# A change to a kernel

A Trainium2 kernel in raw Bass. Each change is traced through the code before it is run; then its result is given, and at the end why.

## The inputs

The reference program's inputs, by name, type and shape:

~~~text
x: float32 [8, 1024, 512]
condB_zX: float32 [8]
condB_zY: float32 [8]
condB_zR: float32 [8]
itok_B_0_2: int32 [8]
itok_B_0_7: int32 [8]
itok_B_0_6: int32 [8]
L1_cond_W1: float32 [512, 128]
L1_cond_b1: float32 [128]
L1_cond_v: float32 [128]
L2_cond_weight: float32 [8, 512, 512]
L2_cond_bias: float32 [8, 512]
L3_cond_down_w: float32 [8, 512, 128]
L3_cond_down_b: float32 [8, 128]
L3_cond_up_w: float32 [8, 128, 512]
L3_cond_up_b: float32 [8, 512]
L3_cond_ln_g: float32 [8, 512]
L3_cond_ln_b: float32 [8, 512]
~~~

## The kernel

This version passes the check below. Parts that the changes do not touch are left out, as marked.

~~~python
from contextlib import ExitStack
import numpy as np
import concourse.bass as bass
from concourse import mybir
F32 = mybir.dt.float32
F32R = mybir.dt.float32r
I32 = mybir.dt.int32
ALU = mybir.AluOpType
ACT = mybir.ActivationFunctionType
AX = mybir.AxisListType
P = 128
BIG = -1.0e30
EPS = 1e-5
TABLE = 4
Z_X, Z_Y, CENTRE, MINUS_R = range(TABLE)
def wait_past(eng, sem, count):
    if isinstance(count, int) and count <= 0:
        return
    eng.wait_ge(sem, count)
class Chain:
    def __init__(self, sem, per_batch):
        self.sem, self.per_batch, self.n = sem, per_batch, 0
# ... lines 23 to 30 left out
def build(nc, x, condB_zX, condB_zY, condB_zR, itok_B_0_2, itok_B_0_7, itok_B_0_6,
          L1_W1, L1_b1, L1_v, L2_w, L2_b, L3_dw, L3_db, L3_uw, L3_ub, L3_g, L3_b, out):
    B, S, D = x.shape
    A = L1_W1.shape[1]
    NJ = S // P
    KD = D // P
    NC = NJ // 2
# ... lines 38 to 42 left out
    YB, XB, OB = 3, 2, 4
    EDGE = 32
    with ExitStack() as ctx:
# ... lines 46 to 49 left out
        def sem(name):
            return ctx.enter_context(nc.semaphore(name))
        ident = sb("ident", [P, P])
# ... lines 53 to 57 left out
        raw3 = sb("raw3", [P, 3, B])
        iota_i = sb("iota_i", [P, NJ], I32)
        table = sb("table", [P, TABLE, B])
        xn = sb("xn", [P, NC, 2, D + 2])
        xu = sb("xu", [P, NC, 2, D])
        xd = sb("xd", [P, 2, 2, D])
# ... lines 64 to 80 left out
        wn_wd = sb("wn_wd", [P, KD + 1, D])
        wn = wn_wd[:, 0:KD, :]
        wd = wn_wd[:, KD, :].rearrange("p (k a) -> p k a", a=P)
        w_diagonal = wn_wd[:, :, :].rearrange("p k h -> p (k h)").rearrange("p (k h) -> p k h", h=D + P)[:, :, 0:P]
        wth = sb("wth", [P, KD, D], F32R)
        wtl = sb("wtl", [P, KD, D], F32R)
        vh = sb("vh", [P, KD, P], F32R)
        vl = sb("vl", [P, KD, P], F32R)
        wu = sb("wu", [P, D])
        wuh = sb("wuh", [P, 2, D], F32R)
        wul = sb("wul", [P, 2, D], F32R)
# ... lines 92 to 94 left out
        g_row = sb("g_row", [P, 2, D])
        start_row = sb("start_row", [P, 2, D])
        rest_row = sb("rest_row", [P, 2, D])
        up_row = sb("up_row", [P, D])
        zf = x2f[:, 0, :]
        zh = sb("zh", [P, S], F32R)
        zl = sb("zl", [P, S], F32R)
        x3 = sb("x3", [P, XB, D])
        o_sb = sb("o_sb", [P, OB, D])
# ... lines 104 to 108 left out
        ends = zh[0:2 * EDGE, :].rearrange("p (j m) -> p j m", m=P)
        edge_parts = zl[0:2 * EDGE, 0:D]
# ... lines 111 to 117 left out
        ys = [ps(f"y{i}", D) for i in range(YB)]
        NF = 5
        front_ps = ctx.enter_context(nc.psum_tensor("front_ps", [P, NF, 512], F32))
        pair_a = front_ps[:, 0:2, :].rearrange("p b n -> p (b n)")
        pair_b = front_ps[:, 2:4, :].rearrange("p b n -> p (b n)")
        cbank = front_ps[:, 4, :]
        hidden_ps = (cbank, pair_a[:, 0:512])
        scalars = pair_a[:, 0:3 * B]
# ... lines 126 to 131 stand in the diff
        GROUP_BANK = ((0, 1, 2), (3, 4, 2))
        GROUP_ORDER = (2, 0, 1)
        NG = len(GROUPS)
        off = [0]
        def cols(n):
            off[0] += n
            return small[:, off[0] - n:off[0]]
# ... lines 139 to 153 left out
        rows_taken = sem("rows_taken")
        const_made = sem("const_made")
        table_made = sem("table_made")
# ... lines 157 to 161 left out
        rows_seeded = sem("rows_seeded")
        sides_added = sem("sides_added")
        squared = sem("squared")
        rows_filled = sem("rows_filled")
# ... lines 166 to 183 left out
        x1t_ready = sem("x1t_ready")
# ... lines 185 to 203 left out
        x2h_ready = sem("x2h_ready")
        x2l_ready = sem("x2l_ready")
        wn_ready = sem("wn_ready")
        v_ps = sem("v_ps")
        vh_ready = sem("vh_ready")
        vl_ready = sem("vl_ready")
        bz_ps = sem("bz_ps")
        bz_ready = sem("bz_ready")
        wt_ps = sem("wt_ps")
        wth_ready = sem("wth_ready")
        wtl_ready = sem("wtl_ready")
        wuh_ready = sem("wuh_ready")
        wul_ready = sem("wul_ready")
        g_loaded = [sem(f"g_loaded{q}") for q in range(2)]
        z_ps = sem("z_ps")
        zf_ready = sem("zf_ready")
        zl_ready = sem("zl_ready")
        y_ps = sem("y_ps")
        y_seeded = sem("y_seeded")
        x3_ready = sem("x3_ready")
# ... lines 224 to 233 left out
        dve_setup = sem("dve_setup")
        pool_own = sem("pool_own")
        x_loaded = [sem(f"x_loaded{c}") for c in range(NC)]
        above_loaded = [sem(f"above_loaded{c}") for c in range(NC)]
        below_added = [sem(f"below_added{c}") for c in range(NC)]
        base_stored = [sem(f"base_stored{i}") for i in range(XB)]
        stored = [sem(f"stored{i}") for i in range(OB)]
        LAST, FIRST_LAST = B - 1, 2
        CONST_DMAS, SCALAR_DMAS, EDGE_DMAS, CONST_MADE = 3, 3, 4, 3
        ABOVE_DMAS = [4] + [1] * (NC - 1)
        BELOW_DMAS = [1] * (NC - 1) + [4]
        def bank(b, t):
            return ys[(NJ * b + t) % YB]
        def half(h):
            return slice(h * HALF, (h + 1) * HALF)
        def blk(j):
            return slice(j * P, (j + 1) * P)
        def run(opening, first, steady, last):
            opening()
            first()
            for b in range(B - 2):
                steady(b, b + 1, b + 2, 1 - b % 2)
            steady(B - 2, B - 1, None, 1)
# ... lines 257 to 261 left out
        def _(sp):
            def col(a):
                return a.rearrange("(p o) -> p o", o=1)
            def load_first(c):
                r0 = c * 2 * P
                sp.dma_start(xn[:, c, :, 1:D + 1], x[0:1, r0:r0 + 2 * P, :].rearrange(
                    "b (j p) d -> p (b j) d", p=P)).then_inc(x_loaded[c], 16)
            def load_constants():
                sp.dma_start(w1[:, :, :], L1_W1.rearrange("(k p) a -> p k a", p=P)).then_inc(const_in, 16)
                sp.dma_start(b1_col[:, :], col(L1_b1)).then_inc(const_in, 16)
                sp.dma_start(v_col[:, :], col(L1_v)).then_inc(const_in, 16)
            def load_above(n, c):
                r0, size = c * 2 * P, 2 * P
                if n > 1:
                    sp.wait_ge(l0_done, NC * (n - 1) + c + 1)
                def get(dst, lo, hi):
# ... lines 278 to 282 left out
                    sp.dma_start(dst, src).then_inc(above_loaded[c], 16)
# ... lines 284 to 290 left out
            def load_own(n, c):
                r0 = c * 2 * P
                sp.wait_ge(l0_done, NC * (n - 1) + c + 1)
                sp.dma_start(xn[:, c, :, 1:D + 1], x[bass.ds(n, 1), r0:r0 + 2 * P, :].rearrange(
                    "b (j p) d -> p (b j) d", p=P)).then_inc(x_loaded[c], 16)
            def token(tok, n, count):
                return sp.value_load(tok.rearrange("(o b) -> o b", o=1)[:, bass.ds(n, 1)],
                                     min_val=0, max_val=count - 1)
# ... lines 299 to 304 stand in the diff
                    sp.dma_start(dst, a[bass.ds(token_value, 1), :].to_broadcast([P, D])).then_inc(row_loaded, 16)
                wait_past(sp, start_ready, n)
                wait_past(sp, rest_ready, n)
                fetch(up_row[:, :], L3_ub, profile)
                wait_past(sp, y_seeded, NJ * (n - 1))
                fetch(start_row[:, n % 2, :], L2_b, subject)
                wait_past(sp, x3_ready, NJ * (n - 1))
                fetch(rest_row[:, n % 2, :], L3_b, profile)
                wait_past(sp, wul_ready, n)
                sp.dma_start(wu[:, :], L3_uw[bass.ds(profile, 1), :, :].rearrange("s p h -> p (s h)")
# ... lines 315 to 321 stand in the diff
                sp.dma_start(wd, L3_dw[bass.ds(profile, 1), :, :].rearrange(
                    "s (k p) h -> p (s k) h", p=P)).then_inc(wt_loaded, 16)
                sp.dma_start(b_col[:, :], L2_b[bass.ds(subject, 1), :].rearrange(
                    "s (k p) -> p (s k)", p=P), allow_slow_non_contiguous=True).then_inc(wt_loaded, 16)
                wait_past(sp, bz_ready, n)
                sp.dma_start(bd_col[:, :], L3_db[bass.ds(profile, 1), :].rearrange("s p -> p s")
                             ).then_inc(wt_loaded, 16)
            def load_scale(n):
                profile = tokens[n][1]
                wait_past(sp, y_free, NJ * (n - 1))
                sp.dma_start(g_row[:, n % 2, :], L3_g[bass.ds(profile, 1), :].to_broadcast([P, D])
                             ).then_inc(g_loaded[n % 2], 16)
            def load_mask(n):
                kind = tokens[n][2]
                sp.wait_ge(const_made, 2)
                wait_past(sp, al_ready, n)
                sp.dma_start(mask[:, :], masks[:, bass.ds(kind, 1), :].rearrange("p o m -> p (o m)")
                             ).then_inc(mask_loaded, 16)
            def load_next(m, c):
                if m + 1 < B:
                    load_above(m + 1, c)
                    load_own(m + 1, c)
            def opening():
# ... lines 345 to 351 left out
                load_tokens(0)
# ... lines 353 to 362 left out
                load_tokens(1)
            def first():
                load_rows(1)
                load_scale(1)
                load_next(1, 0)
                load_mask(1)
                load_linear(1)
# ... lines 370 to 376 stand in the diff
                    load_scale(m)
                    load_next(m, 0)
                    load_mask(m)
                    load_linear(m)
# ... lines 381 to 388 stand in the diff
        @block.gpsimd
        def _(pool):
            own = [0]
            def link(ins):
                own[0] += 1
                ins.then_inc(pool_own, 1)
                pool.wait_ge(pool_own, own[0])
            def diagonals():
                link(pool.memset(strip, 0.0))
# ... lines 398 to 400 left out
                for part in range(2):
                    for side in range(2):
                        column = ends_f[:, :, side * (P - 1)]
                        ins = pool.affine_select(
                            out=column, in_=column, compare_op=ALU.not_equal, fill=1.0,
                            base=-EDGE * part - side * NJ, pattern=[[-1, NJ]], channel_multiplier=1)
                        if part + side < 2:
                            link(ins)
                ins.then_inc(ends_made, 1)
                pool.wait_ge(ends_made, 1)
                link(pool.memset(ident[:, :], 0.0))
                pool.affine_select(out=ident[:, :], in_=ident[:, :], compare_op=ALU.not_equal, fill=1.0,
                                   base=0, pattern=[[-1, P]], channel_multiplier=1).then_inc(const_made, 1)
            def constants():
                link(pool.memset(masks[:, :, :], 0.0))
                for kind, (op, sign) in enumerate(((ALU.is_ge, 1), (ALU.is_ge, -1), (ALU.not_equal, 1))):
                    own_block = masks[:, kind, 0:P]
                    link(pool.affine_select(out=own_block, in_=own_block, compare_op=op, fill=BIG,
                                            base=0, pattern=[[-sign, P]], channel_multiplier=sign))
                for kind, (op, sign) in enumerate(((ALU.is_gt, 1), (ALU.is_gt, -1), (ALU.not_equal, 1))):
                    pairs = masks[:, kind, P:P + NB].rearrange("p (a b) -> p a b", b=NJ)
                    link(pool.affine_select(out=pairs, in_=pairs, compare_op=op, fill=BIG, base=0,
                                            pattern=[[sign, NJ], [-sign, NJ]], channel_multiplier=0))
                count = [masks[:, kind, P + NB:MASK] for kind in range(3)]
                link(pool.iota(iota_i[:, :], pattern=[[P, NJ]], base=1, channel_multiplier=1))
                link(pool.tensor_copy(count[0], iota_i[:, :]))
                link(pool.tensor_scalar(count[1], count[0], -1.0, float(S + 1), ALU.mult, ALU.add))
                pool.memset(count[2], float(S - 1)).then_inc(const_made, 1)
                pool.memset(minus_half[:, :], -0.5).then_inc(const_made, 1)
            def add_below(m, c):
# ... lines 431 to 439 left out
                if c == NC - 1:
# ... lines 441 to 446 left out
            def left_and_right(m, c):
                pool.wait_ge(halo, NC * m + c + 1)
                wait_past(pool, l0_done, NC * m + c - 1)
                pool.tensor_tensor(xd[:, c % 2, :, :], xn[:, c, :, 0:D], xn[:, c, :, 2:D + 2],
# ... lines 451 to 455 left out
            def rest_difference(n):
                pool.wait_ge(row_loaded, 48 * n + 48)
                row = rest_row[:, n % 2, :]
                pool.tensor_tensor(row, row, up_row[:, :], ALU.subtract).then_inc(rest_ready, 1)
# ... lines 460 to 464 left out
            def finish(b, t):
                pool.wait_ge(scaled, NJ * b + t + 1)
                pool.wait_ge(base_stored[t % XB], 16 * (NJ // XB * b + t // XB) + 32)
                pool.dma_start(out[bass.ds(b, 1), blk(t), :].rearrange("b p d -> p (b d)"),
                               o_sb[:, t % OB, :], accum_op=ALU.add).then_inc(stored[t % OB], 16)
            def rest_up(n, q):
                pool.wait_ge(wuh_ready, n + 1)
                pool.tensor_tensor(wul[:, q, :], wu[:, :], wuh[:, q, :].bitcast(F32),
                                   ALU.subtract).then_inc(wul_ready, 1)
            def rest_x2(n, q, k):
                pool.wait_ge(x2h_ready, KD * n + k + 1)
                pool.wait_ge(x2s, NG * (KD * n + k + 1))
                pool.tensor_tensor(x2l[q][:, k, :], x2f[:, k % 2, :], x2h[q][:, k, :].bitcast(F32),
                                   ALU.subtract).then_inc(x2l_ready, 1)
# ... lines 479 to 553 left out
        def _(pe):
            mm = pe.matmul
            def split_product(dst, parts, first, last):
                for q, (lhs, rhs) in enumerate(parts):
                    ins = mm(dst, lhs, rhs, start=first and q == 0, stop=last and q == len(parts) - 1,
                             skip_group_check=True)
                return ins
            def transpose_x1(n, q, c):
# ... lines 562 to 568 stand in the diff
                    for j in range(2):
                        ins = pe.transpose(pair[:, k * 2 * P + j * P:k * 2 * P + (j + 1) * P],
                                           x1[q][:, k, 2 * c + j, :], ident[:, :])
                ins.then_inc(xt_ps, 1)
            def fill(bank):
                pe.wait_ge(edges_clear, 1)
                mm(bank, filler[:, 0:P], filler, start=True, stop=True).then_inc(rows_filled, 1)
            def keep_warm():
                pe.wait_ge(edges_clear, 1)
                mm(pair_b[:, 0:512], filler[:, 0:P], filler, start=True, stop=True)
            def spread_scalars():
                pe.wait_ge(scalars_in, 16 * SCALAR_DMAS)
# ... lines 581 to 591 stand in the diff
                mm(row_ps[t], ends[:, t, :], edge_parts, start=False, stop=True, skip_group_check=True
                   ).then_inc(rows_summed, 1)
            def score_hidden(n, q, h):
                pe.wait_ge(x1t_ready, NC * n + 2 * h + 2)
                if n == 0:
                    pe.wait_ge(const_in, 16 * CONST_DMAS)
# ... lines 598 to 604 stand in the diff
                ins.then_inc(h_ps, 1)
            def spread_scores(n, h):
                pe.wait_ge(th_ready, 2 * n + h + 1)
                pe.wait_ge(x1t_ready, NC * n + 3)
                mm(pair_b[:, half(h)], v_col[:, 0:1].to_broadcast([P, P]), th[:, half(h)], start=True, stop=True
                   ).then_inc(sc_ps, 1)
            def scores_by_row(n):
                pe.wait_ge(th_ready, 2 * n + 2)
                for j in range(NJ):
                    ins = mm(SN[:, j:j + 1], th[:, blk(j)], v_col[:, :], start=True, stop=True)
                ins.then_inc(sn_ps, 1)
            def down_through_w(n):
                pe.wait_ge(wn_ready, n + 1)
                pe.wait_ge(th_ready, 2 * n + 2)
                for hb in range(KD):
                    for ob in range(KD):
                        ins = mm(pair_a[:, blk(hb)], wn[:, ob, blk(hb)], wd[:, ob, :],
                                 start=ob == 0, stop=ob == KD - 1)
                ins.then_inc(v_ps, 1)
                for ob in range(KD):
                    ins = mm(BZ, wd[:, ob, :], b_col[:, ob:ob + 1], start=ob == 0, stop=ob == KD - 1)
                ins.then_inc(bz_ps, 1)
            def block_sums(n):
# ... lines 628 to 630 left out
                mm(ZG, ones[:, :], E_ROW, start=True, stop=True).then_inc(g_ps, 1)
            def transpose_w(n, part):
                if part == 0:
                    pe.wait_ge(x2s, KD * NG * (n + 1))
                for hb in W_PARTS[part]:
                    if hb == 3:
                        pe.wait_ge(zf_ready, 4 * n + 4)
                    for ob in range(KD):
# ... lines 639 to 644 stand in the diff
                pe.wait_ge(vl_ready, n + 1)
                pe.wait_ge(bz_ready, n + 1)
                for j in range(4 * h, 4 * h + 4):
                    ins = pe.transpose(pair_a[:, blk(j)], pn[:, blk(j)], ident[:, :])
                ins.then_inc(pt_ps, 1)
            def transpose_alpha(n):
                pe.wait_ge(al_ready, n + 1)
                pe.wait_ge(sb_read, 2 * n + 2)
                for j in range(NJ):
                    ins = pe.transpose(pair_b[:, blk(j)], AL[:, j:j + 1].to_broadcast([P, P]), ident[:, :])
                ins.then_inc(al_ps, 1)
            def pool_blocks(n, q, k, groups):
                for g in groups:
# ... lines 658 to 667 left out
                    for j in range(j0, j1):
                        o = (j - j0) * (P + 1)
                        ins = mm(front_ps[:, GROUP_BANK[k % 2][g], o:o + P + 1], x1[q][:, k, j, :],
# ... lines 671 to 679 left out
                            pe.wait_ge(x2l_ready, KD * n + k + 1)
                        ins = split_product(pair_a[:, half(h)], (
                            (vh[:, k, :], x2h[q][:, k, half(h)]), (vl[:, k, :], x2h[q][:, k, half(h)]),
                            (vh[:, k, :], x2l[q][:, k, half(h)])), k == 0, k == KD - 1)
                    if k == KD - 1:
                        ins.then_inc(z_ps, 1)
            def linear(b, q, t):
# ... lines 687 to 694 stand in the diff
                ins.then_inc(y_ps, 1)
            def adapter_up(b, q, t):
                y = bank(b, t)
                pe.wait_ge(x3_ready, NJ * b + t + 1)
                if t == 0:
                    pe.wait_ge(wul_ready, b + 1)
                if t % (NJ // 2) == 0:
                    pe.wait_ge(zl_ready, 2 * b + t // (NJ // 2) + 1)
                ins = split_product(y[:, :], (
                    (zh[:, blk(t)], wuh[:, q, :]), (zh[:, blk(t)], wul[:, q, :]),
                    (zl[:, blk(t)], wuh[:, q, :])), False, True)
                ins.then_inc(u_ps, 1)
            def opening():
                keep_warm()
                fill(ys[0][:, :])
                spread_scalars()
                keep_warm()
# ... lines 712 to 727 stand in the diff
                score_hidden(0, 0, 1)
# ... lines 729 to 736 stand in the diff
                transpose_alpha(0)
                pool_blocks(0, 0, 0, (1,))
                pool_blocks(0, 0, 0, (0,))
                pool_blocks(0, 0, 0, (2,))
                pool_blocks(0, 0, 1, (0, 1))
                pool_blocks(0, 0, 1, (2,))
                pool_blocks(0, 0, 2, (0, 1))
                pool_blocks(0, 0, 2, (2,))
# ... lines 745 to 753 stand in the diff
                linear(0, 0, 1)
                adapter_up(0, 0, 0)
                transpose_x1(1, 1, 2)
                transpose_x1(1, 1, 3)
                score_hidden(1, 1, 0)
                score_hidden(1, 1, 1)
                spread_scores(1, 0)
# ... lines 761 to 831 left out
        def _(act):
            def copy(dst, src):
                return act.activation(dst, src, ACT.Identity)
            def reflect(m, c):
                act.wait_ge(x_loaded[c], 16 * m + 16)
                copy(xn[:, c, :, 0:D + 2:D + 1], xn[:, c, :, 2:D:D - 3]).then_inc(halo, 1)
# ... lines 838 to 850 left out
            def scale_edges():
                act.wait_ge(table_made, 1)
                act.wait_ge(edges_in, 16 * EDGE_DMAS)
                zy = table[0:EDGE, Z_Y, 0:1]
                act.activation(edges_y, edges, ACT.Identity, scale=zy).then_inc(edges_scaled, 1)
                act.activation(edge_parts[0:EDGE, :], edges, ACT.Identity, scale=zy).then_inc(edges_split, 1)
            def square(c):
                act.wait_ge(x_loaded[c], 16)
                wait_past(act, l0_done, c - 1)
                act.activation(square0[:, c % 2, :, :], xn[:, c, :, 1:D + 1], ACT.Square).then_inc(squared, 1)
            def seed_rows(c):
                act.wait_ge(sides_added, c + 1)
                act.wait_ge(rows_filled, min(2 * c + 2, 4))
                wait_past(act, l0_done, c - 1)
                for j in range(2):
                    act.activation(row_ps[2 * c + j], xd[:, c % 2, j, :], ACT.Identity,
                                   scale=scalar(Z_X, 0)).then_inc(rows_seeded, 1)
            def centre(m, c):
                act.wait_ge(around, NC * (m - 1) + c + 1)
                act.activation(xd[:, c % 2, :, :], xn[:, c, :, 1:D + 1], ACT.Identity,
                               bias=scalar(CENTRE, m), scale=scalar(MINUS_R, m)
                               ).then_inc(c_done, 1)
            def keep_x1t(n, q, c):
                act.wait_ge(xt_ps, NC * n + c + 1)
                wait_past(act, y_ps, NJ * (n - 2) + 2 * c + 2)
                pair = (pair_b, pair_a)[c % 2]
                copy(x1t[q][:, :, c * 2 * P:(c + 1) * 2 * P],
                     pair[:, :].rearrange("p (k q) -> p k q", k=KD)).then_inc(x1t_ready, 1)
# ... lines 879 to 887 left out
            def row_exps(n):
                act.wait_ge(negm_ready, n + 1)
                for j in range(NJ):
                    ins = act.activation(pn[:, blk(j)], pn[:, blk(j)], ACT.Exp, bias=NEGM[:, j:j + 1],
                                         accum_out=ZD[:, j:j + 1])
                ins.then_inc(p_exp, 1)
            def round_v(n):
                act.wait_ge(v_ps, n + 1)
                wait_past(act, z_ps, 2 * n)
                copy(vh[:, :, :], pair_a[:, 0:KD * P].rearrange("p (k q) -> p k q", k=KD)
# ... lines 898 to 907 stand in the diff
                copy(wuh[:, q, :], wu[:, :]).then_inc(wuh_ready, 1)
            def keep_p(n, h):
                act.wait_ge(pt_ps, 2 * n + h + 1)
                if h == 0:
                    copy(pt[:, :, P], E_ROW)
                copy(pt[:, 4 * h:4 * h + 4, 0:P], pair_a[:, half(h)].rearrange("p (j l) -> p j l", l=P)
                     ).then_inc(pt_ready, 1)
            def keep_alpha(n):
                act.wait_ge(al_ps, n + 1)
                wait_past(act, x2s, KD * NG * n)
                copy(alb[:, :], pair_b[:, :]).then_inc(alb_ready, 1)
            def round_x2(n, q, k):
                act.wait_ge(x2s, NG * (KD * n + k + 1))
                copy(x2h[q][:, k, :], x2f[:, k % 2, :]).then_inc(x2h_ready, 1)
            def adapter_relu(n, h):
                act.wait_ge(bz_ready, n + 1)
                act.wait_ge(z_ps, 2 * n + h + 1)
                wait_past(act, u_ps, NJ * n - NJ // 2 + h * (NJ // 2))
                act.activation(zf[:, half(h)], pair_a[:, half(h)], ACT.Relu,
                               bias=bz[:, 0:1]).then_inc(zf_ready, 1)
                act.activation(zh[:, half(h)], pair_a[:, half(h)], ACT.Relu,
                               bias=bz[:, 0:1]).then_inc(zf_ready, 1)
# ... lines 930 to 936 stand in the diff
            def scale(b, t):
                o = o_sb[:, t % OB, :]
                act.wait_ge(rstd_ready, NJ * b + t + 1)
                act.wait_ge(y_free, NJ * b + t + 1)
                act.activation(o, o, ACT.Identity, scale=rstd[:, t % OB:t % OB + 1]).then_inc(scaled, 1)
            def store_base(b, t):
                act.wait_ge(x3_ready, NJ * b + t + 1)
                act.dma_start(out[bass.ds(b, 1), blk(t), :].rearrange("b p d -> p (b d)"),
                              x3[:, t % XB, :]).then_inc(base_stored[t % XB], 16)
            def store_last(t):
                act.wait_ge(last_sum, t - FIRST_LAST + 1)
                act.dma_start(out[LAST:LAST + 1, blk(t), :].rearrange("b p d -> p (b d)"),
                              o_sb[:, t % OB, :]).then_inc(last_stored[t % OB], 16)
            def opening():
                load_scalars()
# ... lines 952 to 960 stand in the diff
                seed_rows(1)
                square(2)
                seed_rows(2)
                keep_x1t(0, 0, 0)
                square(3)
                seed_rows(3)
                keep_x1t(0, 0, 1)
                keep_x1t(0, 0, 2)
# ... lines 969 to 974 stand in the diff
                reflect(1, 0)
# ... lines 976 to 981 stand in the diff
                centre(1, 0)
                keep_p(0, 0)
                keep_p(0, 1)
                reflect(1, 3)
                keep_alpha(0)
                round_x2(0, 0, 0)
                seed(0, 0)
                round_x2(0, 0, 1)
                round_x2(0, 0, 2)
                round_x2(0, 0, 3)
                round_up(1, 1)
                centre(1, 1)
# ... lines 994 to 1003 stand in the diff
                seed(0, 1)
                keep_x1t(1, 1, 1)
                keep_x1t(1, 1, 2)
                keep_x1t(1, 1, 3)
                seed(0, 2)
                seed(0, 3)
# ... lines 1010 to 1014 left out
            def steady(b, n, m, q):
# ... lines 1016 to 1033 left out
                if m is not None:
                    centre(m, 0)
# ... lines 1036 to 1052 left out
                round_w(n, 0)
                if m is not None:
                    centre(m, 1)
# ... lines 1056 to 1061 left out
                round_w(n, 1)
                round_w(n, 2)
# ... lines 1064 to 1066 left out
                if m is not None:
                    centre(m, 2)
# ... lines 1069 to 1071 left out
                if m is not None:
                    centre(m, 3)
# ... lines 1074 to 1099 left out
            for q in range(OB):
                direct = len([t for t in range(FIRST_LAST, NJ) if t % OB == q])
                act.wait_ge(stored[q], 16 * (B * NJ // OB - direct) + 16)
                act.wait_ge(last_stored[q], 16 * direct)
        @block.vector
        def _(dve):
            front = Chain(dve_front, 13)
# ... lines 1107 to 1118 stand in the diff
                dve.memset(ends_f, 0.0).then_inc(edges_clear, 1)
# ... lines 1120 to 1125 stand in the diff
                link(dve.tensor_scalar(table[:, MINUS_R, :], zr, -1.0, None, ALU.mult))
                centre = table[:, CENTRE, :]
                link(dve.tensor_scalar(centre, zx, -2.0, 1.0, ALU.mult, ALU.add))
                link(dve.scalar_tensor_tensor(out=centre, in0=zy, scalar=-2.0, in1=centre,
                                              op0=ALU.mult, op1=ALU.add))
                dve.tensor_tensor(centre, centre, zr, ALU.add).then_inc(table_made, 1)
                dve.wait_ge(table_made, 1)
            def make_sides():
                dve.wait_ge(beside_made, 1)
                dve.tensor_scalar(beside, beside, scalar(Z_Y, 0), None, ALU.mult).then_inc(beside_made, 1)
                dve.wait_ge(beside_made, 2)
                dve.scalar_tensor_tensor(out=sides, in0=strip[:, 1:P + 1], scalar=scalar(CENTRE, 0),
                                         in1=beside, op0=ALU.mult, op1=ALU.add).then_inc(sides_made, 1)
            def make_ends():
                dve.wait_ge(ends_made, 1)
                dve.tensor_copy(ends, ends_f).then_inc(ends_ready, 1)
            def split_edges():
                dve.wait_ge(edges_scaled, 1)
                dve.wait_ge(edges_split, 1)
                dve.tensor_tensor(edge_parts[EDGE:2 * EDGE, :], edges_y, edge_parts[0:EDGE, :].bitcast(F32),
                                  ALU.subtract).then_inc(edges_split, 1)
            def add_sides(c):
                dve.wait_ge(halo, c + 1)
                wait_past(dve, rows_seeded, 2 * c - 2)
                dve.tensor_tensor(xd[:, c % 2, :, :], xn[:, c, :, 0:D], xn[:, c, :, 2:D + 2],
                                  ALU.add).then_inc(sides_added, 1)
            def add_around(m, c):
                dve.wait_ge(scaled_rows, NC * (m - 1) + c + 1)
                dve.wait_ge(pool_a, NC * (m - 1) + c + 1)
# ... lines 1155 to 1157 left out
            def first_diffuse(q, c):
                dve.wait_ge(squared, c + 1)
                for j in range(2):
                    dve.wait_ge(rows_summed, 2 * c + j + 1)
                    ins = dve.scalar_tensor_tensor(
# ... lines 1163 to 1165 left out
                    ins.then_inc(rows_taken, 1)
                dve.wait_ge(rows_taken, 2 * c + 2)
                dve.sem_inc(l0_done, 1)
            def times_x(m, c):
                dve.wait_ge(c_done, NC * (m - 1) + c + 1)
                dve.tensor_tensor(xd[:, c % 2, :, :], xd[:, c % 2, :, :], xn[:, c, :, 1:D + 1],
                                  ALU.mult).then_inc(own_done, 1)
            def diffuse(m, q, c):
                dve.wait_ge(own_done, NC * (m - 1) + c + 1)
# ... lines 1175 to 1179 left out
            def add_identity(n):
# ... lines 1181 to 1183 left out
                ident_all = ident[:, :].rearrange("p (o h) -> p o h", o=1).to_broadcast([P, KD, P])
                dve.tensor_tensor(w_diagonal, w_diagonal, ident_all, ALU.add).then_inc(wn_ready, 1)
# ... lines 1186 to 1197 left out
            def maxima(n):
# ... lines 1199 to 1207 left out
                front.mark(dve.tensor_tensor(ARG[:, 0:NJ], SN, MI, ALU.subtract))
# ... lines 1209 to 1211 left out
                front.mark(dve.tensor_tensor(by_j(ARG[:, NJ:NJ + NB]), by_j(KM), mcar_all, ALU.subtract))
# ... lines 1213 to 1215 left out
                dve.tensor_tensor(ARG[:, NJ + NB:], MCAR, M, ALU.subtract).then_inc(arg_ready, 1)
            def rest_v(n):
                dve.wait_ge(vh_ready, n + 1)
                dve.tensor_tensor(vl[:, :, :], pair_a[:, 0:KD * P].rearrange("p (k q) -> p k q", k=KD),
                                  vh[:, :, :].bitcast(F32), ALU.subtract).then_inc(vl_ready, 1)
# ... lines 1221 to 1240 left out
            def probabilities(n, h):
                for j in range(4 * h, 4 * h + 4):
                    ins = dve.scalar_tensor_tensor(out=pn[:, blk(j)], in0=pn[:, blk(j)],
                                                   scalar=RZ[:, j:j + 1], in1=ident[:, :],
                                                   op0=ALU.mult, op1=ALU.add)
                ins.then_inc(pn_ready, 1)
            def adapter_bias(n):
                dve.wait_ge(bz_ps, n + 1)
                wait_past(dve, zf_ready, 4 * n)
# ... lines 1250 to 1258 stand in the diff
                    sums = front_ps[:, GROUP_BANK[k % 2][g], 0:(j1 - j0) * (P + 1)].rearrange(
                        "p (o i c) -> p o i c", o=1, c=P + 1)[:, :, :, P]
                    ins = dve.tensor_tensor(prod[:, k % 2, :, j0:j1], sums.to_broadcast([P, NJ, j1 - j0]),
                                            by_j(KAP)[:, :, j0:j1], ALU.mult)
                ins.then_inc(products_made, 1)
            def carry(k):
                return CC[:, (k + 1) * NJ:(k + 2) * NJ]
# ... lines 1266 to 1268 left out
            def add_carry(n, k, g):
# ... lines 1270 to 1277 left out
                for j in range(j0, j1):
                    o = (j - j0) * (P + 1)
                    ins = dve.scalar_tensor_tensor(
                        out=x2f[:, k % 2, blk(j)], in0=alb[:, blk(j)], scalar=carry(k)[:, j:j + 1],
                        in1=front_ps[:, GROUP_BANK[k % 2][g], o:o + P], op0=ALU.mult, op1=ALU.add)
                ins.then_inc(x2s, 1)
            def rest_z(n, h):
                dve.wait_ge(zf_ready, 4 * n + 2 * h + 2)
                dve.tensor_tensor(zl[:, half(h)], zf[:, half(h)], zh[:, half(h)].bitcast(F32),
                                  ALU.subtract).then_inc(zl_ready, 1)
# ... lines 1288 to 1302 left out
            def subtract_mean(b, q, t):
                dve.wait_ge(g_loaded[b % 2], 16 * (b // 2) + 16)
                dve.scalar_tensor_tensor(out=o_sb[:, t % OB, :], in0=bank(b, t)[:, :],
                                         scalar=mv[:, t % OB, 0:1], in1=g_row[:, q, :],
                                         op0=ALU.subtract, op1=ALU.mult).then_inc(y_free, 1)
# ... lines 1308 to 1314 left out
                dve.tensor_tensor(x3[:, t % XB, :], bank(b, t)[:, :], rest_row[:, b % 2, :],
                                  ALU.add).then_inc(x3_ready, 1)
            def sum_last(t):
                dve.wait_ge(rstd_ready, NJ * LAST + t + 1)
                dve.wait_ge(x3_ready, NJ * LAST + t + 1)
                dve.wait_ge(y_free, NJ * LAST + t + 1)
                o = o_sb[:, t % OB, :]
# ... lines 1322 to 1330 stand in the diff
                add_sides(2)
                first_diffuse(0, 1)
                add_sides(3)
                first_diffuse(0, 2)
                first_diffuse(0, 3)
                add_identity(0)
                mask_scores(0, 0)
# ... lines 1338 to 1353 stand in the diff
                add_carry(0, 0, 0)
                add_carry(0, 0, 1)
                carry_products(0, 1)
                carry_sums(0, 1)
                add_carry(0, 1, 2)
                add_carry(0, 1, 0)
# ... lines 1360 to 1364 left out
                add_carry(0, 2, 1)
                carry_products(0, 3)
                carry_sums(0, 3)
                add_carry(0, 3, 2)
                add_carry(0, 3, 0)
                add_carry(0, 3, 1)
# ... lines 1371 to 1380 stand in the diff
                keep_x3(0, 0)
                diffuse(1, 1, 2)
                diffuse(1, 1, 3)
                rest_z(0, 1)
                moments(0, 0)
                subtract_mean(0, 0, 0)
# ... lines 1387 to 1390 left out
            def steady(b, n, m, q):
# ... lines 1392 to 1440 left out
                rest_w(n, 0)
# ... lines 1442 to 1451 left out
                rest_w(n, 1)
                rest_w(n, 2)
# ... lines 1454 to 1473 left out
            def last():
# ... lines 1475 to 1493 left out
                sum_last(5)
                subtract_mean(LAST, 1, 6)
                keep_x3(LAST, 7)
                sum_last(6)
                moments(LAST, 7)
                subtract_mean(LAST, 1, 7)
# ... lines 1500 to 1506 stand in the diff
        "L3_cond_down_b", "L3_cond_up_w", "L3_cond_up_b", "L3_cond_ln_g", "L3_cond_ln_b"]
def kernel(**inputs):
    import concourse.bacc as bacc
    from concourse.bass_utils import run_bass_kernel_spmd
    nc = bacc.Bacc("TRN2", target_bir_lowering=False, num_devices=1)
    arrays, args = {}, []
# ... lines 1513 to 1520 left out
~~~

## The check

Each version is built for the chip and then run in the instruction-level simulator with its race detector on. The run must end, and the outputs must be finite and agree with the reference within bounds. A version can fail by a data race, a semaphore race, a deadlock, NaN or inf, wrong values, a read of memory that it has not written, or a refusal by the build. The simulator fills memory that was never written with NaN and refuses most reads of bytes that still belong to an earlier tile.

## Change 1, to the kernel above

~~~diff
--- before.py
+++ after.py
@@ -126,6 +126,9 @@
         row_ps = [ys[0][:, :], ys[1][:, :], ys[2][:, :], cbank] * 2
         W_PARTS = ((0, 1), (2,), (3,))
         w_ps = (pair_b, cbank, pair_a[:, 0:D])
+        w0_ps = (ys[0], ys[1], ys[2], ys[0])
+        def w_parts(n):
+            return 3 * n + (1 if n else 0)
         SN, ZG = cbank[:, 0:NJ], cbank[:, NJ:2 * NJ]
         BZ = pair_a[:, 512:513]
         GROUPS = ((0, 3), (3, 6), (6, 8))
@@ -299,6 +302,9 @@
             tokens = {}
             def load_tokens(n):
                 tokens[n] = (token(itok_B_0_7, n, NSUB), token(itok_B_0_6, n, NPROF), token(itok_B_0_2, n, 3))
+            def load_next_tokens(n):
+                if n < B:
+                    load_tokens(n)
             def load_rows(n):
                 subject, profile, _ = tokens[n]
                 def fetch(dst, a, token_value):
@@ -315,7 +321,7 @@
                              ).then_inc(up_loaded, 16)
             def load_linear(n):
                 subject, profile, _ = tokens[n]
-                wait_past(sp, wt_ps, 3 * n)
+                wait_past(sp, wt_ps, w_parts(n))
                 wait_past(sp, bz_ps, n)
                 sp.dma_start(wn, L2_w[bass.ds(subject, 1), :, :].rearrange(
                     "s (k p) h -> p (s k) h", p=P)).then_inc(wt_loaded, 16)
@@ -370,7 +376,7 @@
                 load_next(1, 1)
                 load_next(1, 2)
                 load_next(1, 3)
-                load_tokens(2)
+                load_next_tokens(2)
             def steady(b, n, m, q):
                 if m is not None:
                     load_rows(m)
@@ -381,8 +387,7 @@
                     load_next(m, 1)
                     load_next(m, 2)
                     load_next(m, 3)
-                    if m + 1 < B:
-                        load_tokens(m + 1)
+                    load_next_tokens(m + 1)
             def last():
                 pass
             run(opening, first, steady, last)
@@ -562,7 +567,7 @@
                 if n == 0:
                     pe.wait_ge(const_made, 1)
                 pe.wait_ge(l0_done, NC * n + c + 1)
-                wait_past(pe, *((wtl_ready, 3 * n - 2), (wtl_ready, 3 * n), (x1t_ready, NC * n + 1),
+                wait_past(pe, *((wtl_ready, w_parts(n) - 2), (wtl_ready, w_parts(n)), (x1t_ready, NC * n + 1),
                                 (x1t_ready, NC * n + 2))[c])
                 pair = (pair_b, pair_a)[c % 2]
                 for k in range(KD):
@@ -581,11 +586,12 @@
                 pe.wait_ge(ones_made, 1)
                 mm(scalars, ones[0:1, :], raw3[0:1, :, :].rearrange("p q b -> p (q b)"), start=True, stop=True
                    ).then_inc(scalars_ps, 1)
-            def sum_rows(t):
+            def sum_sides(t):
                 pe.wait_ge(rows_seeded, t + 1)
                 if t == 0:
                     pe.wait_ge(sides_made, 1)
                 mm(row_ps[t], sides, xn[:, t // 2, t % 2, 1:D + 1], start=False, stop=False, skip_group_check=True)
+            def sum_ends(t):
                 if t == 0:
                     pe.wait_ge(ends_ready, 1)
                     pe.wait_ge(edges_split, 2)
@@ -598,7 +604,7 @@
                     pe.wait_ge(rows_taken, NJ)
                 if h == 0:
                     wait_past(pe, x2s, KD * NG * n)
-                    wait_past(pe, wtl_ready, 3 * n - 1)
+                    wait_past(pe, wtl_ready, w_parts(n) - 1)
                 for k in range(KD):
                     ins = mm(hidden_ps[h], w1[:, k, :], x1t[q][:, k, half(h)],
                              start=k == 0, stop=k == KD - 1)
@@ -639,6 +645,14 @@
                         ins = pe.transpose(w_ps[part][:, (hb - W_PARTS[part][0]) * D + ob * P:
                                                       (hb - W_PARTS[part][0]) * D + (ob + 1) * P],
                                            wn[:, ob, blk(hb)], ident[:, :])
+                ins.then_inc(wt_ps, 1)
+            def transpose_first_w(hb):
+                pe.wait_ge(wn_ready, 1)
+                pe.wait_ge(rows_taken, NJ)
+                if hb == 3:
+                    pe.wait_ge(wtl_ready, 1)
+                for ob in range(KD):
+                    ins = pe.transpose(w0_ps[hb][:, blk(ob)], wn[:, ob, blk(hb)], ident[:, :])
                 ins.then_inc(wt_ps, 1)
             def transpose_p(n, h):
                 pe.wait_ge(pn_ready, 2 * n + h + 1)
@@ -687,8 +701,8 @@
                 y = bank(b, t)
                 pe.wait_ge(y_seeded, NJ * b + t + 1)
                 for k in range(KD):
-                    if t == 0 and k != 1:
-                        pe.wait_ge(wtl_ready, 3 * b + (1, 1, 2, 3)[k])
+                    if t == 0 and (k != 1 or b == 0):
+                        pe.wait_ge(wtl_ready, w_parts(b) + ((1, 1, 2, 3) if b else (1, 2, 3, 4))[k])
                     ins = split_product(y[:, :], (
                         (x2h[q][:, k, blk(t)], wth[:, k, :]), (x2h[q][:, k, blk(t)], wtl[:, k, :]),
                         (x2l[q][:, k, blk(t)], wth[:, k, :])), False, k == KD - 1)
@@ -712,16 +726,24 @@
                 fill(ys[1][:, :])
                 fill(ys[2][:, :])
                 fill(cbank)
-                sum_rows(0)
-                sum_rows(1)
-                sum_rows(2)
-                sum_rows(3)
+                sum_sides(0)
+                sum_sides(1)
+                sum_ends(0)
+                sum_sides(2)
+                sum_ends(1)
+                sum_sides(3)
+                sum_ends(2)
+                sum_ends(3)
                 transpose_x1(0, 0, 0)
-                sum_rows(4)
-                sum_rows(5)
+                sum_sides(4)
+                sum_ends(4)
+                sum_sides(5)
+                sum_ends(5)
                 transpose_x1(0, 0, 1)
-                sum_rows(6)
-                sum_rows(7)
+                sum_sides(6)
+                sum_ends(6)
+                sum_sides(7)
+                sum_ends(7)
                 transpose_x1(0, 0, 2)
                 transpose_x1(0, 0, 3)
                 score_hidden(0, 0, 0)
@@ -729,8 +751,12 @@
                 spread_scores(0, 0)
                 spread_scores(0, 1)
                 scores_by_row(0)
+                transpose_first_w(0)
+                transpose_first_w(1)
+                transpose_first_w(2)
                 down_through_w(0)
                 block_sums(0)
+                transpose_first_w(3)
                 transpose_p(0, 0)
             def first():
                 transpose_p(0, 1)
@@ -745,9 +771,6 @@
                 pool_blocks(0, 0, 3, (0, 1))
                 pool_blocks(0, 0, 3, (2,))
                 adapter_down(0, 0)
-                transpose_w(0, 0)
-                transpose_w(0, 1)
-                transpose_w(0, 2)
                 transpose_x1(1, 1, 0)
                 linear(0, 0, 0)
                 transpose_x1(1, 1, 1)
@@ -898,10 +921,13 @@
                      ).then_inc(vh_ready, 1)
             def round_w(n, part):
                 lo, hi = W_PARTS[part][0], W_PARTS[part][-1] + 1
-                act.wait_ge(wt_ps, 3 * n + part + 1)
+                act.wait_ge(wt_ps, w_parts(n) + part + 1)
                 wait_past(act, y_ps, NJ * n)
                 copy(wth[:, lo:hi, :], w_ps[part].rearrange("p (k q) -> p k q", k=hi - lo)
                      ).then_inc(wth_ready, 1)
+            def round_first_w(hb):
+                act.wait_ge(wt_ps, hb + 1)
+                copy(wth[:, hb, :], w0_ps[hb][:, :]).then_inc(wth_ready, 1)
             def round_up(n, q):
                 act.wait_ge(up_loaded, 16 * n + 16)
                 wait_past(act, y_free, NJ * (n - 1))
@@ -930,7 +956,7 @@
             def seed(b, t):
                 act.wait_ge(start_ready, b + 1)
                 if NJ * b + t < YB:
-                    act.wait_ge(rows_taken, NJ)
+                    act.wait_ge(wtl_ready, (4, 2, 3)[t])
                 else:
                     act.wait_ge(y_free, NJ * b + t - YB + 1)
                 copy(bank(b, t)[:, :], start_row[:, b % 2, :]).then_inc(y_seeded, 1)
@@ -952,9 +978,9 @@
                 load_edges()
                 reflect(0, 0)
                 square(0)
-                scale_edges()
                 reflect(0, 1)
                 seed_rows(0)
+                scale_edges()
                 reflect(0, 2)
                 square(1)
                 reflect(0, 3)
@@ -969,6 +995,9 @@
                 keep_x1t(0, 0, 3)
                 hidden(0, 0)
                 hidden(0, 1)
+                round_first_w(0)
+                round_first_w(1)
+                round_first_w(2)
                 round_up(0, 0)
             def first():
                 small_exps(0)
@@ -976,6 +1005,7 @@
                 reflect(1, 1)
                 row_exps(0)
                 round_v(0)
+                round_first_w(3)
                 reflect(1, 2)
                 scale_rows(1, 0)
                 scale_rows(1, 1)
@@ -994,10 +1024,7 @@
                 scale_rows(1, 2)
                 scale_rows(1, 3)
                 adapter_relu(0, 0)
-                round_w(0, 0)
                 adapter_relu(0, 1)
-                round_w(0, 1)
-                round_w(0, 2)
                 centre(1, 2)
                 keep_x1t(1, 1, 0)
                 centre(1, 3)
@@ -1107,12 +1134,7 @@
             back = Chain(dve_back, NJ)
             def by_j(a):
                 return a.rearrange("p (a b) -> p a b", b=NJ)
-            def make_table():
-                made = [0]
-                def link(ins):
-                    made[0] += 1
-                    ins.then_inc(dve_setup, 1)
-                    dve.wait_ge(dve_setup, made[0])
+            def clear_tiles():
                 dve.memset(filler, 0.0).then_inc(edges_clear, 1)
                 dve.memset(edges, 0.0).then_inc(edges_clear, 1)
                 dve.memset(ones[:, :], 1.0).then_inc(ones_made, 1)
@@ -1120,6 +1142,12 @@
                 dve.wait_ge(strip_made, 1)
                 dve.tensor_tensor(beside, strip[:, 0:P], strip[:, 2:P + 2],
                                   ALU.add).then_inc(beside_made, 1)
+            def write_table():
+                made = [0]
+                def link(ins):
+                    made[0] += 1
+                    ins.then_inc(dve_setup, 1)
+                    dve.wait_ge(dve_setup, made[0])
                 dve.wait_ge(scalars_ps, 1)
                 zx, zy, zr = (scalars[:, q * B:(q + 1) * B] for q in range(3))
                 link(dve.tensor_copy(table[:, Z_X:Z_Y + 1, :], scalars[:, 0:2 * B].rearrange("p (q b) -> p q b", b=B)))
@@ -1250,9 +1278,13 @@
                 dve.tensor_tensor(bz[:, :], BZ, bd_col[:, :], ALU.add).then_inc(bz_ready, 1)
             def rest_w(n, part):
                 lo, hi = W_PARTS[part][0], W_PARTS[part][-1] + 1
-                dve.wait_ge(wth_ready, 3 * n + part + 1)
+                dve.wait_ge(wth_ready, w_parts(n) + part + 1)
                 dve.tensor_tensor(wtl[:, lo:hi, :], w_ps[part].rearrange("p (k q) -> p k q", k=hi - lo),
                                   wth[:, lo:hi, :].bitcast(F32), ALU.subtract).then_inc(wtl_ready, 1)
+            def rest_first_w(hb):
+                dve.wait_ge(wth_ready, hb + 1)
+                dve.tensor_tensor(wtl[:, hb, :], w0_ps[hb][:, :], wth[:, hb, :].bitcast(F32),
+                                  ALU.subtract).then_inc(wtl_ready, 1)
             def carry_products(n, k):
                 dve.wait_ge(p_mm, KD * n + k + 1)
                 for g, (j0, j1) in enumerate(GROUPS):
@@ -1322,9 +1354,10 @@
                 dve.scalar_tensor_tensor(out=o, in0=o, scalar=rstd[:, t % OB:t % OB + 1], in1=x3[:, t % XB, :],
                                          op0=ALU.mult, op1=ALU.add).then_inc(last_sum, 1)
             def opening():
+                add_sides(0)
+                write_table()
+                make_sides()
                 make_ends()
-                add_sides(0)
-                make_sides()
                 split_edges()
                 add_sides(1)
                 first_diffuse(0, 0)
@@ -1338,16 +1371,20 @@
                 mask_scores(0, 1)
             def first():
                 maxima(0)
+                rest_first_w(0)
+                rest_first_w(1)
                 adapter_bias(0)
                 block_weights(0)
                 row_weights(0)
                 rest_v(0)
+                rest_first_w(2)
                 probabilities(0, 0)
                 probabilities(0, 1)
                 add_around(1, 0)
                 add_around(1, 1)
                 times_x(1, 0)
                 diffuse(1, 1, 0)
+                rest_first_w(3)
                 carry_products(0, 0)
                 carry_sums(0, 0)
                 add_carry(0, 0, 2)
@@ -1371,10 +1408,7 @@
                 times_x(1, 1)
                 add_around(1, 2)
                 diffuse(1, 1, 1)
-                rest_w(0, 0)
-                rest_w(0, 1)
                 add_around(1, 3)
-                rest_w(0, 2)
                 times_x(1, 2)
                 rest_z(0, 0)
                 times_x(1, 3)
@@ -1500,7 +1534,7 @@
                 sum_last(7)
             for slot in range(XB):
                 dve.sem_inc(base_stored[slot], 16)
-            make_table()
+            clear_tiles()
             run(opening, first, steady, last)
 _INS = ["x", "condB_zX", "condB_zY", "condB_zR", "itok_B_0_2", "itok_B_0_7", "itok_B_0_6",
         "L1_cond_W1", "L1_cond_b1", "L1_cond_v", "L2_cond_weight", "L2_cond_bias", "L3_cond_down_w",
~~~

### Trace

1. Hunks in order.
 - Setup: `w0_ps` maps first-batch W parts to ys[0], ys[1], ys[2], ys[0]; `w_parts(n)` is the offset.
 - SP: `load_linear` uses `w_parts`; `load_next_tokens` guards n < B.
 - PE: `transpose_x1` and `score_hidden` use new counts; `sum_rows` splits into `sum_sides` and `sum_ends`; `transpose_first_w` is new; `linear` has new wtl counts; the opening interleaves row sums and adds four transposes; `first` drops `transpose_w(0, 0..2)`.
 - ACT: `round_w` counts; new `round_first_w`; `seed` waits on wtl_ready; `scale_edges` moves behind `seed_rows(0)`; `first` drops `round_w(0, 0..2)`.
 - DVE: `make_table` splits into `clear_tiles` and `write_table`; `rest_w` counts; new `rest_first_w`; the opening puts `add_sides(0)` before `write_table`; `first` is rearranged.

2. Counts. Batch 0 now gives 4 increments each to wt_ps, wth_ready and wtl_ready, later batches 3. Before batch 1 the total is 4 and `w_parts(1)` = 3+1 = 4; before batch 2 it is 7 and `w_parts(2)` = 7. `round_w(1, 0)` waits for wt_ps 5. `linear(0,·,0)` waits for 1, 2, 3, 4; for b=1 it waits for 5, 5, 6, 7, skipping k=1. The sums agree.

3. Are ys[0..2] free for the first W transposes? `transpose_first_w` waits `rows_taken, NJ`, so the eight row sums have been read. hb=3 reuses ys[0] and waits `wtl_ready, 1`; `rest_first_w(0)` itself follows wth_ready 1, so both readers of ys[0] are finished. `seed(0,0)` waits for 4, `seed(0,1)` for 2 and `seed(0,2)` for 3, each being the last subtraction from its bank. This closes.

4. Does the new order deadlock? PE reaches `transpose_first_w(3)` after `block_sums(0)` and needs wtl_ready 1. DVE gives it after `maxima(0)`, from wth_ready 1 in the ACT opening. ACT `round_first_w(3)` follows `round_v(0)`; PE issues hb=3 before `transpose_p(0,0)`. DVE `rest_first_w(3)` precedes `carry_products`, and `seed(0,0)` comes later on ACT. No cycle shows in the printed lines.

5. Row sums: `sum_ends(0)` now comes after `sum_sides(1)`. Sides and ends of one t go to the same `row_ps[t]` in order, and the neighbour t uses another bank. t=4 reuses ys[1]? The list is four entries repeated, so t=4 uses ys[0]. Its seed waits `l0_done` via `wait_past(act, l0_done, c - 1)` with c=2, thus 1, which is chunk 0 with t=0 and 1. That closes.

6. Who guards the table? `seed_rows(0)` runs `act.activation(row_ps[...], xd[...], ACT.Identity, scale=scalar(Z_X, 0))`, and `scalar(Z_X, 0)` takes its per-partition scale from the table. Its waits are `sides_added, 1`, `rows_filled, 2`, and `wait_past(act, l0_done, -1)`, which returns at once. None is table_made. Formerly ACT ran `scale_edges()` first, whose first line is `act.wait_ge(table_made, 1)`; also DVE finished `make_table()` before `add_sides(0)`, so sides_added implied the table.

7. Both covers are now gone. The ACT order is `reflect(0, 0)`, `square(0)`, `reflect(0, 1)`, `seed_rows(0)`, `scale_edges()`. The DVE order is `clear_tiles()`, `add_sides(0)`, `write_table()`. The sides_added increment is attached to an add that DVE issues before the table's first write. Might rows_filled carry the order? `fill` waits edges_clear 1, set by the filler memset; two fills and `spread_scalars` stand around it. `spread_scalars` only produces scalars_ps, from which DVE later writes the table. PE does not wait for table_made there. x_loaded and squared say nothing of the table either. So ACT's read of table[:, Z_X, 0] and DVE's `dve.tensor_copy(table[:, Z_X:Z_Y + 1, :], ...)` have no ordering edge. Depending on timing the read meets old or unwritten bytes, or the finished value. The body of `scalar` is not printed, but its calls are operands and both old covers lay elsewhere.

8. Removed `transpose_w(0, 2)` carried `pe.wait_ge(zf_ready, 4 * n + 4)`, i.e. both halves of `adapter_relu(0, ·)` had read pair_a. PE now goes `adapter_down(0, 0)` (writes pair_a), `transpose_x1(1, 1, 0)` (pair_b), `linear(0, 0, 0)`, `transpose_x1(1, 1, 1)` (writes pair_a). The last waits l0_done 6 and wtl_ready 4, the latter met long before. `linear(0,0,0)` waits y_seeded 1, from `seed(0, 0)`, issued on ACT before `adapter_relu(0, 0)`.

9. Could l0_done 6 depend on the relu? It comes from `diffuse(1, 1, 1)`, fed by `centre(1, 1)` and `add_around(1, 1)`. The DVE instructions ahead of it include `add_around(1, 2)`, fed by `scale_rows(1, 2)`. ACT runs all of these before `adapter_relu(0, 0)`. In the printed lines nothing orders PE's write of banks 0 and 1 after ACT's read. The Trainium skill's PSUM page says the hardware neither arbitrates nor stalls when a TensorE write and a ScalarE read meet in one bank and quadrant; it raises a collision. This is a second unordered pair.

10. For pair_b, the removed `x2s, KD * NG * (n + 1)` wait is replaced: `adapter_down` waits x2l_ready 4, and `rest_x2` waited x2s 12 before it. The carry reads of banks 2 to 4 are finished. This one closes.

11. Weighing: the table read in `seed_rows(0)` comes first and has no ordering edge on any schedule; the pair_a overwrite follows in `first`. Unwritten NaN in the table is a possible face of the first fault, but the missing order is the certain part. The forecast is a data race report.

Verdict before the run: it fails with a data race (chance of passing: 3 in 100).

### Result

The version failed with a data race.

~~~text
RaceCondition: Single-core race (core 0)
READ(table) without proper synchronization with prior op WRITE(table) which is DVE instruction #7, but this READ is only synchronized with DVE instructions through #6.
Prior Instruction I-5688 : DVE TensorCopy wait:S[scalars_ps]>=1 out=[dt.float32@table_set:[[32, 128], [1, 16]]] in=[dt.float32@front_ps_set:[[2560, 128], [1, 16]]]  update:S[dve_setup]++1
Current Instruction I-4423 : ACT Activation wait:S[rows_filled]>=2 out=[dt.float32@y0_set:[[512, 128], [1, 512]]] in=[dt.float32@xd_set:[[2048, 128], [1, 512]], 0, dt.float32@table_set:[[32, 128], [1, 1]], 0] func=ActivationFunctionType.Identity  update:S[rows_seeded]++1
~~~

## Trying a fix

Steps 6 and 7 found it: I-4423 is `seed_rows(0)` reading `table`, `rows_filled` 2 its wait; I-5688 is DVE instruction #7, the `tensor_copy` after `scalars_ps` 1. Only #6 is covered. Steps 8 and 9 name a second missing order, on `pair_a`, mended too.

~~~diff
--- before.py
+++ after.py
@@ -774,4 +774,5 @@
                 transpose_x1(1, 1, 0)
                 linear(0, 0, 0)
+                pe.wait_ge(zf_ready, 4)
                 transpose_x1(1, 1, 1)
                 linear(0, 0, 1)
@@ -885,4 +886,6 @@
                 act.wait_ge(sides_added, c + 1)
                 act.wait_ge(rows_filled, min(2 * c + 2, 4))
+                if c == 0:
+                    act.wait_ge(table_made, 1)
                 wait_past(act, l0_done, c - 1)
                 for j in range(2):
~~~

`table_made` reaches 1 after the last table write, which needs `scalars_ps` but nothing from `seed_rows`, so no cycle arises. `zf_ready` 4 comes from both halves of `adapter_relu(0, ...)`, fed by the earlier `adapter_down(0, 0)`; PE formerly waited for it even sooner. The counts stay unchanged. The remaining risk is an alias or a wait in left-out lines that relied on the old order, so a pass is likely but not certain. Chance of passing: 80 in 100.

The patched version gave wrong values.

~~~text
output 0 (8, 1024, 512): relative error 2.193e-02 (under 2e-2 is asked for); farthest at (0, 193, 342): -1.4887325763702393 for -0.8000293970108032
~~~

### A second try, on top of the first

The races are gone; wrong values they hid now show. Output 0 is farthest at (0, 193, 342): batch 0, tile 1, `ys[1]`. Each `transpose_first_w` puts four 128-column transposes into one bank. Each likely starts its own group. The Trainium skill's PSUM page says such a start clears the whole bank's written-bits in the written quadrants. After `ob` 3 only columns 384 to 511 stay set. `seed` writes the bias through ACT, which sets no bit, so `linear`, with first=False, overwrites it in columns 0 to 383; 342 is one. Tiles 0 to 2 of batch 0 suffer. The repair must leave all 512 columns set: four identity matmuls, only the first with start=True, do so without another pass over the bank or a use of `filler`.

~~~diff
--- before.py
+++ after.py
@@ -653,5 +653,6 @@
                     pe.wait_ge(wtl_ready, 1)
                 for ob in range(KD):
-                    ins = pe.transpose(w0_ps[hb][:, blk(ob)], wn[:, ob, blk(hb)], ident[:, :])
+                    ins = mm(w0_ps[hb][:, blk(ob)], wn[:, ob, blk(hb)], ident[:, :],
+                             start=ob == 0, stop=True, skip_group_check=True)
                 ins.then_inc(wt_ps, 1)
             def transpose_p(n, h):
~~~

With start only at `ob` 0, the three later blocks find clear bits, overwrite and set them, so all 512 columns accumulate onto the seed. The product with `ident` gives the same transposed block, and counts and waits stay as they are. For `hb` 3 the start clears `ys[0]` again. Remaining risks are a helper setting that plain `mm` lacks and a second numerical fault; the column and tile fit this cause well. Chance of passing: 88 in 100.

The patched version passed the check.

The run passes: the written-bits cause is borne out, and the reading that each `pe.transpose` starts its own group, a guess at an unprinted helper, fits the result. The patched version was not run on a chip. The patch cures the faults. It adds two waits: `seed_rows(0)` waits for the table, and PE waits for both relu halves before `transpose_x1(1, 1, 1)`. That second wait was never tested alone and is not proven needed.

## Why change 1 failed

Two rules decide the case. The Trainium skill's architecture page says that engines run in parallel and synchronize only through semaphores. The kernel before the change had two covers for the table read: `scale_edges()`, with its table_made wait, preceded `seed_rows(0)` on ACT, and `make_table()`, ending in such a wait, preceded `add_sides(0)` on DVE. The change removed both. A chip could scale the row seeds by stale bytes.

The second rule is about written-bits: a matmul without a start flag adds where the bit is set and overwrites where it is clear, and an ACT write changes no bit. Before the change, the last TensorE writes to the `ys` banks ahead of `seed` were the full-width `fill` and the row sums, which add without a start flag. All the columns stayed set. The W transposes went to `w_ps` banks, where nothing is seeded by ACT afterwards.

The trace in hindsight. The forecast was right, and by the real cause; steps 6 and 7 decided it. The message confirms that `scalar(Z_X, 0)`, whose body was left out, reads the table. Step 10 leans on partly unprinted waits in `adapter_down`.

The missing order of steps 8 and 9 was mended together with the first, so no run reported it.

Step 3 checked who reads the `ys` banks, not their written-bits. That was a further fault, which the race report hid.

To carry over. When a producer is moved behind another instruction on its engine, or a waiting call is moved later or removed, list every read that relied on that wait implicitly. When new matmuls or transposes use a bank that is later seeded by another engine and accumulated without a start flag, also follow its written-bits.
